# A change to a kernel

A Trainium2 kernel in raw Bass. Each change is traced through the code before it is run; then its result is given, and at the end why.

## The inputs

The reference program's inputs, by name, type and shape:

~~~text
x: float32 [4, 512, 512]
fside_BxSxS_0: float32 [4, 512, 512]
cond_512: float32 [4, 128]
L0_cond_w: float32 [512]
L0_cond_u: float32 [512]
L0_ffn_rms_weight: float32 [512]
L0_ffn_router_w: float32 [512, 8]
L0_ffn_w_gate: float32 [8, 512, 256]
L0_ffn_w_up: float32 [8, 512, 256]
L0_ffn_w_down: float32 [8, 256, 512]
L0_ffn_sw_gate: float32 [512, 256]
L0_ffn_sw_up: float32 [512, 256]
L0_ffn_sw_down: float32 [256, 512]
L1_cond_w: float32 [512]
L1_cond_u: float32 [512]
L1_ffn_gate_w: float32 [32, 512]
L1_ffn_w1: float32 [32, 512, 352]
L1_ffn_w2: float32 [32, 352, 512]
L1_ffn_w3: float32 [32, 512, 352]
L1_ffn_sw1: float32 [512, 704]
L1_ffn_sw2: float32 [704, 512]
L1_ffn_sw3: float32 [512, 704]
~~~

## The kernel

This version passes the check below. Parts that the changes do not touch are left out, as marked.

~~~python
from contextlib import ExitStack
import concourse.bass as bass
from concourse import mybir
P = 128
T = 2048
D = 512
NT = T // P
ROWS = T + 512
CAP = 512
F32 = mybir.dt.float32
F16 = mybir.dt.float16
I32 = mybir.dt.int32
# ... lines 13 to 26 left out
R0, S1, R1, NBLK = 16, 55, 87, 215
# ... lines 28 to 30 left out
def kind(n):
    if n < R0:
        return "shared", 0, n
    if n < S1:
        return "routed", 0, n - R0
# ... lines 36 to 38 left out
def finished(n):
    what, l, j = kind(n)
    if what == "shared" and l == 1:
        return S1 + j // 2, j % 2 == 0, j % 2 == 1
    return (n if n < S1 else n - 16), True, True
def xslot(n):
    what, l, j = kind(n)
# ... lines 46 to 73 left out
AHEAD_AT = (18432, 21504, 0, 24576, 3072)
# ... lines 75 to 81 left out
def stages():
    done = dict(load=0, hi=0, lo=0)
    def loads(n, upto):
        for _ in range(n):
# ... lines 86 to 89 left out
    def splits(n, low=True):
        for _ in range(n):
# ... lines 92 to 100 left out
    def weights(n, upto):
        for _ in range(n):
# ... lines 103 to 135 left out
            return
        half[0] += 1
        if second:
            yield from second_half(u)
            yield "k_out", u
            made.append(u)
        else:
            yield "k_fwd", u
            yield "k_bwd", u
    def after_half():
        u, second = divmod(half[0], 2)
        if second and raised[0] < u + 1 < 32:
            raised[0] = u + 1
            yield "k_exp", u + 1
    def block(n, what):
        yield what, n
    for s in range(15):
        now = [i for i in range(NT) if gate_step(i) == s]
        turned = [i for i in range(NT) if gate_step(i) + 1 == s]
        b = s - 7
        if s >= 14:
            yield from loads(2, 27)
        for g in range(2):
            if s == 4 * g + 10:
                yield "r_top", g
                yield "r_red", g
        for i in turned:
            yield "f_hi", i
        yield "k_fwd", s
        yield "k_exp", s + 1
        for i in now:
            yield "gate", i
        for i in now:
            yield "f_sq", i
        yield "k_bwd", s
        if s >= 1:
            yield "k_turn", s - 1
        for i in turned:
            yield "f_lo", i
            yield "row", i
            yield "x_turn", i
        for i in range(3, NT):
            if i < 14 and min(i + 2, 14) == s:
                yield "x_load", i
        for i in range(12):
            if min(i + 4, 14) == s:
                yield "f_tanh", i
        yield from second_half(s, low_half() if s >= 5 else ())
        if b >= 0:
            yield "gu_pe", b
        for i in turned:
            yield "f_turn", i
            yield "logit", i
        if b >= 0:
            yield "gu", b
        if b >= 1:
            yield "h_turn", b - 1
        for i in now:
            yield "f_var", i
        yield "k_out", s
        for g in range(2):
            if s == 4 * g + 10:
                yield "r_pos", g
                yield "r_wts", g
                yield "r_copy", g
        if s < 14:
            yield from loads(2, 27)
        if 8 <= s < 12:
            yield "w_load", AHEAD[s - 8]
        if s < 3:
            yield from splits(1)
        elif s >= 4:
            yield from splits(1, low=False)
        if b >= 2:
            yield "down", b - 2
        if b >= 1:
            yield "h_low", b - 1
        if s == 2:
            yield "dummies", 0
        if 3 <= s < 11:
# ... lines 216 to 221 stand in the diff
    def split_row(i):
        yield "f_hi", i
        yield "f_lo", i
        yield "row", i
    yield from loads(2, 27)
    yield "x_load", 14
    yield "f_hi", 9
    yield "k_fwd", 15
    yield "k_exp", 16
    yield "gate", 10
    yield "gate", 11
    yield "f_sq", 10
    yield "f_sq", 11
    yield "k_bwd", 15
    yield "k_turn", 14
    yield "f_turn", 9
    yield "f_lo", 9
    yield "row", 9
    yield "x_turn", 9
    yield "x_load", 15
    for i in range(12, 15):
        yield "f_tanh", i
    yield from second_half(15, late_piece())
    yield "gu_pe", 8
    yield "k_out", 15
    yield "gu", 8
    yield "f_tanh", 15
    yield "k_turn", 15
    yield "f_turn", 10
    yield "f_hi", 10
    yield "f_turn", 11
    yield "h_turn", 7
    yield "gate", 12
    yield "gate", 13
    yield "f_lo", 10
    yield "row", 10
    yield "x_turn", 10
    yield "f_sq", 12
    yield "f_sq", 13
# ... lines 261 to 266 stand in the diff
    yield "f_turn", 13
    yield "f_sq", 15
    yield "f_var", 12
    yield "f_var", 13
    yield "r_top", 2
    yield "r_red", 2
    yield "f_var", 14
    yield "f_var", 15
    yield "logit", 12
    yield "f_turn", 14
    yield "f_hi", 11
# ... lines 278 to 283 stand in the diff
    yield "row", 11
    yield "x_turn", 11
    yield "r_wts", 2
    yield "f_hi", 12
    yield "f_hi", 13
    yield "f_lo", 12
    yield "row", 12
# ... lines 291 to 296 stand in the diff
    yield from weights(1, 27)
    yield "r_top", 3
    yield "r_red", 3
    yield "f_lo", 13
    yield "row", 13
    yield "x_turn", 13
    yield "gu_pe", 9
    yield "r_pos", 3
    yield "r_copy", 3
    yield "gu", 9
    yield "h_turn", 8
    yield "down", 7
    yield "h_low", 8
    yield "r_count", 0
    yield "places0", 1
    yield from split_row(14)
    yield from weights(1, 27)
    yield "places0", 2
    yield from weights(1, 27)
    yield from split_row(15)
    yield "r_wts", 3
# ... lines 318 to 323 stand in the diff
    yield "h_turn", 9
    for j in range(3):
        yield "gather", R0 + j
    yield "down", 8
    yield "h_low", 9
    yield from weights(2, 27)
    for n in range(11, R0):
        yield "gu_pe", n
        if n == 11:
            yield "x_turn", 15
        yield from turn_made()
        yield from splits(1, low=False)
        yield from next_half()
        yield "gu", n
        yield from after_half()
        yield from low_half()
# ... lines 340 to 345 stand in the diff
    for n in (R0, R0 + 1):
        yield "x_turn", n
    for j in range(NB0 + 3):
        n = R0 + j
        if n + 3 < S1:
# ... lines 351 to 356 stand in the diff
        if j * 27 // 39 != (j - 1) * 27 // 39 or j >= 39:
            yield from next_half()
        if n - 1 < S1:
            yield "h_turn", n - 1
        if n < S1:
            yield "gu", n
        yield from after_half()
        if n - 2 < S1:
            yield "h_low", n - 2
        if 1 <= j:
            yield "down", n - 3
        if j in (20, 22, 24, 26):
            yield "w_load", 27 + (j - 20) // 2
        if j == 28:
            yield from loads(2, 51)
        if j in (36, 38):
            yield "w_load", 33 + (j - 36) // 2
    while half[0] < 64:
        yield from next_half()
        yield from after_half()
    yield from turn_made()
    for i in range(4):
        yield "y_load", i
# ... lines 380 to 385 stand in the diff
    def rows_of(s):
        if s < NT:
            yield "f_lo", NT + s
            yield "row", NT + s
            yield ("turn" if by_pe(S1 + s) else "x_turn"), S1 + s
    def shared(b, what):
        if 0 <= b < 32:
            yield what, S1 + b
    for s in range(18):
        f = NT + s
        if 1 <= s <= NT:
            yield "f_turn", f - 1
        if s < NT:
            yield "gate", f
            yield "f_hi", f
        if s < 3 or s >= NT:
            yield from rows_of(s)
        if s + 2 < NT:
            yield "pick", s + 2
        if s < 8:
            yield "k_back", s + 8
        for h in (0, 1):
            slot = 2 * s + h
            b = BLOCK_AT.get(slot, -9)
            yield from shared(b, "gu_pe")
            if b >= 0:
                yield from shared(b - 1, "h_turn")
            yield from shared(b, "gu")
            if h == 0 and 3 <= s < NT:
                yield from rows_of(s)
                yield from splits(2 if s in (5, 9) else 1)
            if h == 1 and s % 4 == 1 and s > 1:
                yield "r_pos", 4 + s // 4 - 1
                yield "r_copy", 4 + s // 4 - 1
            elif h == 1 and 1 <= s <= NT:
                yield "logit", f - 1
            for g in range(3):
                if 0 <= slot - 2 - 2 * (4 * g + 6) < 6:
                    yield "hot_pe", 6 * g + slot - 2 - 2 * (4 * g + 6)
            if b >= 0:
                yield from shared(b - 2, "down")
            if h == 1 and s % 4 == 1 and 1 < s <= NT:
                yield "logit", f - 1
            if h == 0 and 4 <= s + 2 < NT:
                yield "y_load", s + 2
            if h == 1 and s + 1 < NT:
                yield "x_sum", s + 1
                yield "f_tanh", f + 1
            for g in range(4):
                if h == 1 and s == 4 * g + 4:
                    yield "r_top", 4 + g
                if h == 0 and s == 4 * g + 5:
                    yield "r_mask", 4 + g
                    yield "r_red", 4 + g
                if h == 1 and s == 4 * g + 5:
                    yield "r_slot", g
                if h == 0 and s == 4 * g + 6:
                    yield "r_wts", 4 + g
                    yield "r_place", g
                if g < 3 and 0 <= slot - 2 * (4 * g + 6) < 6:
                    yield "hot", 6 * g + slot - 2 * (4 * g + 6)
        if 1 <= s < 3:
            yield from splits(1)
        yield from loads(2, 51)
    yield "r_place", 3
    yield from loads(5, 56)
    yield "r_wts", 7
    yield from shared(29, "gu_pe")
    yield from shared(28, "h_turn")
    yield from shared(29, "gu")
    yield from shared(27, "down")
    yield "hot", 18
    yield "hot", 19
    yield from shared(30, "gu_pe")
    yield from shared(29, "h_turn")
    yield "hot_pe", 18
    yield "hot", 20
    yield from shared(30, "gu")
    yield "hot_pe", 19
    yield from shared(28, "down")
# ... lines 466 to 468 left out
    yield from shared(31, "gu_pe")
    yield from shared(30, "h_turn")
# ... lines 471 to 478 left out
    yield from shared(29, "down")
    yield from shared(31, "h_turn")
    yield from shared(30, "down")
    yield from shared(31, "down")
    def turn(n, pe):
        if n < NBLK and by_pe(xslot(n)) == pe:
            yield ("turn" if pe else "x_turn"), xslot(n)
# ... lines 486 to 496 left out
    for n in (R1, R1 + 1):
        yield from turn(n, True)
        yield "weight", n
        yield "gather", n + 4
    for p in range(PAIRS + 1):
# ... lines 502 to 505 left out
        yield from turn(n + 4, False)
        yield from turn(n + 5, False)
        yield from tile_in(3 * p - 1, "f_split")
        yield from tile_in(3 * p, "f_gu")
        if p == 0:
            yield from turn(R1 + 2, True)
        if p >= 1:
            yield "down", n - 2
        yield from pair_weights(p)
        yield from tile_in(3 * p + 1, "f_gu")
        if p == 0:
            yield from turn(R1 + 3, True)
# ... lines 518 to 521 left out
        yield from turn(n + 4, True)
        yield from tile_in(3 * p + 2, "f_gu")
        yield from turn(n + 5, True)
# ... lines 525 to 527 left out
        if p >= 1:
            yield "down", n - 1
# ... lines 530 to 533 left out
def outputs():
    had, out = {}, []
    for n in range(NBLK):
        o, _, last = finished(n)
        if last:
            how = "add" if n >= R1 or n < R0 else "store"
# ... lines 540 to 543 left out
def build(nc, xtok, fT, cst, svec, cond, rout, gatew, W0, W1, Y1):
    with ExitStack() as ctx:
        ctx.enter_context(nc.allow_low_precision(reason="sums of at most 16 ones are exact in float16"))
        def sb(name, shape, dt=F32):
            return ctx.enter_context(nc.sbuf_tensor(name, shape, dt))
        def sem(name):
            return ctx.enter_context(nc.semaphore(name))
# ... lines 551 to 556 left out
        psG = [[ctx.enter_context(nc.psum_tensor(f"psG{a}{c}", [P, 512], F32)) for c in range(2)] for a in range(2)]
        psX = ctx.enter_context(nc.psum_tensor("psX", [P, 512], F32))
        psH = ctx.enter_context(nc.psum_tensor("psH", [P, 512], F32))
        psO = [ctx.enter_context(nc.psum_tensor(f"psO{a}", [P, 512], F32)) for a in range(2)]
        C = sb("C", [P, 528])
        ident, iota, U32f, dconst, tid = C[:, 0:128], C[:, 128:256], C[:, 256:384], C[:, 384:512], C[:, 512:528]
        iota16 = sb("iota16", [P, 128], F16)
        U16 = sb("U16", [P, 128], F16)
        ones16 = sb("ones16", [P, 128], F16)
        ident16 = sb("ident16", [P, 128], F16)
# ... lines 567 to 575 left out
        Whi = sb("Whi", [P, 9 * 3072], F16)
        Wlo = sb("Wlo", [P, 9 * 3072], F16)
# ... lines 578 to 590 left out
        XSall = sb("XSp", [P, 4, 2, 512], F16)
        XSmore = KW[:, :].bitcast(F16).rearrange("p (z x c) -> p z x c", z=4, x=2)
        XSp = [XSall[:, i, :, :] for i in range(4)] + [XSmore[:, i, :, :] for i in range(4)]
        XG = [sb(f"XG{i}", [P, D + 32]) for i in range(3)]
# ... lines 595 to 600 left out
        HSall = sb("HS", [P, 1536], F16)
# ... lines 602 to 614 left out
        mask = sb("mask", [P, 4, 32], F16)
        mred = sb("mred", [P, 32], F16)
        macc = [sb(f"macc{i}", [P, 32], F16) for i in range(5)]
# ... lines 618 to 628 left out
        le = sb("le", [P, 39, 8], F16)
# ... lines 630 to 632 left out
        A0 = RT[0][:, :, :].rearrange("p q c -> p (q c)").bitcast(F16).rearrange("p (n c) -> p n c", n=32)
        B0 = RT[1][:, 0:2, :].rearrange("p q c -> p (q c)").bitcast(F16)[:, 0:32 * NB0].rearrange("p (n j) -> p n j", n=32)
# ... lines 635 to 642 left out
        FS = [RT[1][:, :, :].rearrange("p q c -> p (q c)").bitcast(F16)[:, i * 1536:i * 1536 + 1536].rearrange(
# ... lines 644 to 670 left out
        r_sub, r_ex, r_et, r_mask, r_wd, r_red, r_pos, r_posr, r_hot, r_tab, r_idx, r_cnt, r_cni, r_exp, r_wk, r_sl = (
            sem(n) for n in ("r_sub", "r_ex", "r_et", "r_mask", "r_wd", "r_red", "r_pos", "r_posr", "r_hot", "r_tab",
                             "r_idx", "r_cnt", "r_cni", "r_exp", "r_wk", "r_sl"))
        v_link = sem("v_link")
        w_scl, w_hi, w_lov, w_lop = (sem(n) for n in ("w_scl", "w_hi", "w_lov", "w_lop"))
        b_turned, b_x, b_wsl, b_gu, b_tanh, b_sil, b_h, b_ht, b_hshi, b_sub, b_hslo, b_down, b_out0, b_outv, b_outa = (sem(n) for n in (
            "b_turned", "b_x", "b_wsl", "b_gu", "b_tanh", "b_sil", "b_h", "b_ht", "b_hshi", "b_sub", "b_hslo",
            "b_down", "b_out0", "b_outv", "b_outa"))
        b_clear, b_fgu, b_ftanh, b_fsil, b_fh, b_fhi, b_flo = (sem(n) for n in (
            "b_clear", "b_fgu", "b_ftanh", "b_fsil", "b_fh", "b_fhi", "b_flo"))
        V, A, G, S, M = nc.vector, nc.scalar, nc.gpsimd, nc.sync, nc.tensor
# ... lines 682 to 699 left out
        def staged(k):
            l, e, c0, cw, at, who = PIECES[k]
            if k in AHEAD:
                m = AHEAD.index(k)
                to = AHEAD_AT[m // 2]
                return (Whi, Wlo)[m % 2][:, to:to + 2 * cw].bitcast(F32), d_staged[m], 16
# ... lines 706 to 717 left out
        def bank(o):
            return 0 if S1 <= o < 71 else o % 2
        def shared_of(o):
            return o - S1 + 1
        def routed_of(o):
            return o - R0 + 1 if o < S1 else o - 71 + NB0 + 1
# ... lines 724 to 726 left out
        def place_of(z):
            if z < 11:
                return XSp[(z + 2) % 4][:, :, :].rearrange("p x c -> p (x c)")
            if z == 11:
                return RT[0][:, 3, :].bitcast(F16)
            if z < NT:
                return RT[1][:, z - 12, :].bitcast(F16)
            if z < S1:
                return XG[(z - R0) % 3][:, 0:512].bitcast(F16)
            if z < 71:
                return XG[2][:, 0:512].bitcast(F16)
            return XG1[(z - 71) % 4][:, 0:512].bitcast(F16)
        def gathered(eng, z):
            if z < S1:
                g = z - R0
# ... lines 742 to 767 left out
        def k_bank(n):
            return psX if n < KX else psG[0][1]
        def f_bank(f):
            return psG[0][1] if f < 11 or f in (12, 14) else psX
# ... lines 772 to 776 left out
        def h_bank(n):
            return psX if R0 - 1 <= n < S1 and n % 2 else psH
        def h_free(eng, n):
            count = n - 1 if R0 - 1 <= n < S1 else n
            if count >= 1:
                eng.wait_ge(b_hslo, count)
        def f_psum(t):
            return (psG[0][0], psG[0][1], psG[1][0], psG[1][1], psH)[t % 5]
        l_bank = [psG[1][1], psX]
# ... lines 786 to 790 left out
        def _(eng):
            def setup(_):
                for dst, src in ((C[:, :], cst), (sv[:, :], svec), (cnd[:, :, :], cond),
                                 (rw[0][:, :, :], rout), (rw[1][:, :, :], gatew)):
                    S.dma_start(dst, src).then_inc(d_const, 16)
            def dummies(_):
# ... lines 797 to 857 left out
            def w_load(k):
# ... lines 859 to 869 left out
                if k in AHEAD and l == 1:
                    eng.wait_ge(b_down, R0 + {24576: 0, 0: NT, 3072: 2 * NT}[AHEAD_AT[AHEAD.index(k) // 2]])
                at, there, count = staged(k)
                S.dma_start(at, WD[l][e][:, c0:c0 + cw]).then_inc(there, 16)
            def down(n):
                what, l, j = kind(n)
                o, first, last = finished(n)
# ... lines 877 to 883 left out
            def end(_):
# ... lines 885 to 887 left out
            mine = dict(setup=setup, dummies=dummies, first=first, k_load=k_load, k_store=k_store, k_back=k_back, x_load=x_load,
                        y_load=y_load, row=row, x_turn=x_turn, r_wts=r_wts, w_load=w_load, down=down,
# ... lines 890 to 894 left out
        def _(eng):
# ... lines 896 to 921 left out
            def gather(n):
# ... lines 923 to 931 left out
                if l == 0:
# ... lines 933 to 938 left out
                    to, there = XG[j % 3][:, 0:D], d_g[j % 3]
                else:
# ... lines 941 to 948 left out
                    to, there = XG1[j % 4], d_g1[j % 4]
                G.indirect_dma_start(
                    out=to, out_offset=None, in_=X[l][:, :],
                    in_offset=bass.IndirectOffsetOnAxis(ap=idx[l][:, j:j + 1], axis=0)).then_inc(there, 16)
            def down(n):
                what, l, j = kind(n)
                o, first, last = finished(n)
                if what == "shared" and l == 0:
                    eng.wait_ge(b_out0, n + 1)
# ... lines 958 to 981 left out
            mine = dict(k_mul=k_mul, k_num=k_num_, f_var=f_var_, w_lo=w_lo, gather=gather, pick=pick, down=down)
# ... lines 983 to 986 left out
        def _(eng):
            def setup(_):
# ... lines 989 to 1107 left out
            def turn(z):
                eng.wait_ge(b_turned, turns(z)[0])
                x_free(eng, ring_before(z))
                A.copy(XSp[ring(z)][:, :, :].rearrange("p x c -> p (x c)"), psX[:, :].bitcast(F16)).then_inc(b_x, 1)
            def gu(n):
                l, a = kind(n)[1], n % 2
                F = INNER[l]
# ... lines 1115 to 1117 left out
                A.activation(H32[a][:, 0:F], psG[a][0][:, 0:F], ACT.Tanh, scale=0.5 * UN).then_inc(b_tanh, 1)
            def h_turn(n):
# ... lines 1120 to 1129 left out
            def f_gu(t):
# ... lines 1131 to 1149 left out
            def h_low(n):
# ... lines 1151 to 1153 left out
            def down(n):
# ... lines 1155 to 1157 left out
                o, first, last = finished(n)
# ... lines 1159 to 1161 left out
                if what == "shared":
                    A.activation(OB[o % 4][:, :], psO[bank(o)][:, :], ACT.Copy, scale=UN).then_inc(b_out0, 1)
# ... lines 1164 to 1168 left out
                A.activation(OB[o % 4][:, :], psO[bank(o)][:, :], ACT.Copy, scale=scale).then_inc(b_outa, 1)
            mine = dict(setup=setup, k_exp=k_exp, k_fwd=k_fwd, k_turn=k_turn, f_tanh=f_tanh_, f_sq=f_sq_,
                        f_hi=f_hi_, f_turn=f_turn, r_top=r_top, w_hi=w_hi_, turn=turn, gu=gu, h_turn=h_turn,
                        f_gu=f_gu, f_split=f_split, h_low=h_low, down=down)
# ... lines 1173 to 1176 left out
        def _(eng):
# ... lines 1178 to 1182 left out
            def setup(_):
# ... lines 1184 to 1192 left out
                V.tensor_copy(ident16[:, :], ident)
# ... lines 1194 to 1428 left out
            def table0(_):
# ... lines 1430 to 1457 left out
            def table1(_):
                eng.wait_ge(r_tab, 1 + 24)
                rows(1, psO[1][:, 0:NB1], idt)
# ... lines 1461 to 1487 left out
            def clear(_):
# ... lines 1489 to 1491 left out
            def f_gu(t):
# ... lines 1493 to 1515 left out
            def gu(n):
                l, a = kind(n)[1], n % 2
                F = INNER[l]
                g, u = (psG[a][0][:, 0:F], psG[a][0][:, F:2 * F]) if l == 0 else (psG[a][0][:, 0:F], psG[a][1][:, 0:F])
# ... lines 1520 to 1525 left out
            def h_turn(n):
# ... lines 1527 to 1531 left out
            def down(n):
                what, l, j = kind(n)
                o, first, last = finished(n)
# ... lines 1535 to 1539 left out
                V.scalar_tensor_tensor(out=OB[o % 4][:, :], in0=psO[bank(o)][:, :], scalar=UN, in1=before[:, :],
                                       op0=ALU.mult, op1=ALU.add).then_inc(b_outv, 1)
            mine = dict(setup=setup, k_min=k_min_, k_fwd=k_fwd, k_bwd=k_bwd, k_den=k_den_, k_rec=k_rec_,
                        k_out=k_out_, x_sum=x_sum, gate=gate, f_var=f_var_, f_lo=f_lo_, logit=logit, r_top=r_top, r_red=r_red_, r_mask=r_mask_,
                        r_wts=r_wts, r_copy=r_copy, r_slot=r_slot, r_place=r_place, hot=hot, places0=places0, table0=table0, table1=table1, w_lo=w_lo, weight=weight, gu=gu,
                        clear=clear, f_gu=f_gu, f_split=f_split, h_turn=h_turn, down=down)
# ... lines 1546 to 1549 left out
        def _(eng):
            columns = {}
            seen = dict(logit=0, pos=0)
            def k_turn(n):
# ... lines 1554 to 1561 left out
                for q in range(4):
                    op = M.transpose(bank_[:, q * P:q * P + P], FN[n % 2][:, q * P:q * P + P], ident)
# ... lines 1564 to 1569 left out
            def f_turn(f):
# ... lines 1571 to 1580 left out
                for q in range(4):
                    op = M.transpose(bx[:, q * P:q * P + P], XR[f % 6][:, q * P:q * P + P], ident)
                op.then_inc(f_turned, 1)
            def logit(f):
# ... lines 1585 to 1590 left out
                for q in range(4):
                    op = M.matmul(l_bank[l][:, 0:E], f_room(f)[:, q * P:q * P + P], rw[l][:, q, :],
# ... lines 1593 to 1595 left out
            def r_pos_(g):
# ... lines 1597 to 1606 left out
                for q in range(4):
                    outp = psl[:, q * E:q * E + E]
                    op = M.matmul(outp, U16[:, :], mask[:, q, 0:E], start=True, stop=(q == 0 and b == 0))
                    for r in range(q):
                        op = M.matmul(outp, ones16[:, :], mask[:, r, 0:E], start=False, stop=(r == q - 1 and b == 0))
                    if b:
                        op = M.matmul(outp, ones16[:, :], macc[b][:, 0:E], start=False, stop=True)
                op.then_inc(r_pos, 1)
                seen["pos"] += 1
            def hot_pe(h):
# ... lines 1617 to 1620 left out
                for r in range(4):
                    op = M.matmul(psO[1][:, 0:NB1], A16[:, r, :], B16[:, r, 0:NB1], start=(h == 0 and r == 0),
                                  stop=(h == 23 and r == 3))
                op.then_inc(r_tab, 1)
            def r_count(_):
                logits_free()
                eng.wait_ge(r_red, 4)
                M.matmul(l_bank[0][:, 0:8], ones16[:, :], macc[4][:, 0:8], start=True, stop=True).then_inc(r_cnt, 1)
            def table0(_):
                logits_free()
                eng.wait_ge(r_hot, 1)
                for n in range(32):
                    op = M.matmul(l_bank[0][:, 0:NB0], A0[:, n, :], B0[:, n, :], start=(n == 0), stop=(n == 31))
                op.then_inc(r_tab, 1)
            def turn(z):
# ... lines 1636 to 1645 left out
                for q in range(8):
                    op = M.transpose(psX[:, :].bitcast(F16)[:, q * P:q * P + P], place_of(z)[:, q * P:q * P + P],
                                     ident16[:, :])
                op.then_inc(b_turned, 1)
            def gu_pe(n):
                what, l, j = kind(n)
                F, a = INNER[l], n % 2
                hx = XSp[ring(xslot(n))]
                x_there(eng, xslot(n))
                if n >= 2:
                    eng.wait_ge(b_h, n - 1)
                for k in last_pieces(n):
                    eng.wait_ge(*low(k))
                if n == R0:
                    eng.wait_ge(r_exp, 1)
                if n == S1:
                    eng.wait_ge(k_rt, 32)
                    eng.wait_ge(r_idx, 1)
                if what == "routed" and l == 0:
                    r = M.value_load(ebi[0:1, j:j + 1], min_val=0, max_val=7)
                    def w(half_, off, width):
                        return half_[:, bass.ds(r * 3072 + off, width)]
                else:
                    at = 8 * 3072 if l == 0 else place1(32 + j % 2 if what == "shared" else j // 4)
                    def w(half_, off, width):
                        return half_[:, at + off:at + off + width]
                columns[n] = w
                if l == 0:
                    outs = [(psG[a][0][:, 0:512], 0, 512)]
                else:
                    outs = [(psG[a][0][:, 0:F], 0, F), (psG[a][1][:, 0:F], F, F)]
                for q in range(4):
                    off = q * 2 * F
                    for x, half_ in ((0, Whi), (0, Wlo), (1, Whi)):
                        first, last = q == 0 and x == 0 and half_ is Whi, q == 3 and x == 1
                        for o, c, nn in outs:
                            op = M.matmul(o, hx[:, x, q * P:q * P + P], w(half_, off + c, nn), start=first, stop=last)
                op.then_inc(b_gu, 1)
            def f_gu(t):
                p, c = divmod(t, 3)
                n = R1 + 2 * p
                ps, s, at = f_psum(t), ring(xslot(n)), place1(p // 2)
                if c == 0:
                    for h in range(2):
                        x_there(eng, xslot(n + h))
                    for k in last_pieces(n):
                        eng.wait_ge(*low(k))
                if t == 0:
                    eng.wait_ge(b_h, R1)
                if t == 4:
                    eng.wait_ge(b_hslo, R1)
                if t >= 5:
                    eng.wait_ge(b_fh, t - 4)
                def x(which, q):
                    at = XSall if s < 4 else XSmore
                    return at[:, s % 4:s % 4 + 2, which, q * P:q * P + P]
                def sums(cols):
                    return ps[:, cols:cols + 256].rearrange("p (b c) -> p b c", b=2)
                for half_, off in ((0, (0, 128, 256)[c]), (1, (384, 512)[c] if c < 2 else None)):
                    if off is None:
                        break
                    for q in range(4):
                        to = at + spread(q * 640 + off)
                        for which, W in ((0, Whi), (1, Whi), (0, Wlo)):
                            op = M.matmul(sums(half_ * 256), W[:, to:to + P], x(which, q),
                                          start=(q == 0 and which == 0 and W is Whi), stop=(q == 3 and W is Wlo))
                if c == 2:
                    for q in range(4):
                        to = at + q * 1152 + 1024
                        for which in range(2):
                            op = M.matmul(sums(256), Whi[:, to:to + P], x(which, q),
                                          start=(q == 0 and which == 0), stop=(q == 3 and which == 1))
                op.then_inc(b_fgu, 1)
            def h_turn(n):
                a, bank_ = n % 2, h_bank(n)
                eng.wait_ge(b_h, n + 1)
                h_free(eng, n)
                if n == R0 - 1:
                    eng.wait_ge(f_ht, NT)
                if kind(n)[1] == 0:
                    for q in range(2):
                        op = M.matmul(bank_[:, q * P:q * P + P], H32[a][:, q * P:q * P + P], ident, is_transpose=True,
                                      start=(q == 0), stop=(q == 1))
                else:
# ... lines 1730 to 1735 stand in the diff
                if n == 0:
                    eng.wait_ge(s_c16, 1)
                M.matmul(h_bank(n)[:, 0:w], ident16[:, :], hs(n)[:, 0, 0:w], start=False, stop=True,
                         skip_group_check=True).then_inc(b_sub, 1)
            def down(n):
                what, l, j = kind(n)
                NK = NKS[l]
                o, first, last = finished(n)
                if n < R1:
                    eng.wait_ge(b_hslo, n + 1)
                else:
                    eng.wait_ge(b_flo, 3 * (j // 2) + 3)
                if first:
                    before = o - 1 if S1 < o < 71 or o == S1 else o - 2
                    if o == 71:
                        eng.wait_ge(r_idx, 2)
                    elif before >= 0 and (before < R0 or S1 <= before < 71):
                        if before < R0:
                            eng.wait_ge(b_out0, before + 1)
                        else:
                            eng.wait_ge(b_outv, shared_of(before))
                    elif before >= 0:
                        eng.wait_ge(b_outa, routed_of(before))
                off0 = 8 * INNER[l] if n < R1 else 2560
                def h(x, q):
                    if n >= R1:
                        return FS[j // 2 % 2][:, x, q, j % 2 * P:j % 2 * P + P]
                    return hs(n)[:, x, q * P:q * P + P]
                def w(half_, off):
                    if n >= R1:
                        to = place1(j // 4) + spread(off)
                        return half_[:, to:to + 512]
                    return columns[n](half_, off, 512)
                for q in range(NK):
                    for x, half_ in ((0, Whi), (0, Wlo), (1, Whi)):
                        op = M.matmul(psO[bank(o)][:, :], h(x, q), w(half_, off0 + q * 512),
                                      start=(q == 0 and x == 0 and half_ is Whi and first),
                                      stop=(q == NK - 1 and x == 1 and last))
# ... lines 1774 to 1780 stand in the diff
def kernel(**inputs):
    import numpy as np
    import concourse.bacc as bacc
    from concourse.bass_utils import run_bass_kernel_spmd
    f = {k: np.asarray(v) for k, v in inputs.items()}
    x = np.ascontiguousarray(f["x"].reshape(2048, 512))
    fT = np.ascontiguousarray(f["fside_BxSxS_0"].reshape(2048, 512).T)
    cst = np.zeros((128, 528), np.float32)
    p = np.arange(128)
    cst[:, 0:128] = np.eye(128)
    cst[:, 128:256] = p[None, :]
    cst[:, 256:384] = p[:, None] < p[None, :]
    cst[:, 384:512] = 2049 + 128 * (p[None, :] % 4) + p[:, None]
    cst[:, 512:528] = 128 * np.arange(16)[None, :] + p[:, None] + 1
    def cols(v):
        return v.reshape(4, 128).T
    svec = np.ascontiguousarray(np.concatenate(
        [cols(f[n]) for n in ("L0_cond_w", "L1_cond_w", "L0_cond_u", "L1_cond_u", "L0_ffn_rms_weight")], axis=1))
    cond = np.ascontiguousarray(np.broadcast_to(f["cond_512"][None], (128, 4, 128)))
    rout = np.ascontiguousarray(f["L0_ffn_router_w"].reshape(4, 128, 8).transpose(1, 0, 2))
    gatew = np.ascontiguousarray(f["L1_ffn_gate_w"].T.reshape(4, 128, 32).transpose(1, 0, 2))
    def pack(gate, up, downw, nk):
        e, _, F = gate.shape
        gu = np.concatenate([gate, up], axis=2).reshape(e, 4, 128, 2 * F).transpose(0, 2, 1, 3).reshape(e, 128, 8 * F)
        dp = np.zeros((e, nk * 128, 512), np.float32)
        dp[:, :F] = downw
        dp = dp.reshape(e, nk, 128, 512).transpose(0, 2, 1, 3).reshape(e, 128, nk * 512)
        return np.ascontiguousarray(np.concatenate([gu, dp], axis=2))
    W0 = pack(np.concatenate([f["L0_ffn_w_gate"], f["L0_ffn_sw_gate"][None]]),
              np.concatenate([f["L0_ffn_w_up"], f["L0_ffn_sw_up"][None]]),
              np.concatenate([f["L0_ffn_w_down"], f["L0_ffn_sw_down"][None]]), 2)
    def halves(a):
        return a.reshape(512, 2, 352).transpose(1, 0, 2)
    W1 = pack(np.concatenate([f["L1_ffn_w1"], halves(f["L1_ffn_sw1"])]),
              np.concatenate([f["L1_ffn_w3"], halves(f["L1_ffn_sw3"])]),
              np.concatenate([f["L1_ffn_w2"], f["L1_ffn_sw2"].reshape(2, 352, 512)]), 3)
    order = np.concatenate([np.arange(352), np.arange(672, 704), np.arange(352, 608)])
    gu = W1[0:32, :, 0:2816].reshape(32, 128, 4, 704)
    main = np.concatenate([gu[:, :, :, order].reshape(32, 128, 2560), W1[0:32, :, 2816:]], axis=2)
    W1[0:32] = np.concatenate([main.reshape(32, 128, 4, 1024), gu[:, :, :, 608:672]], axis=3).reshape(32, 128, 4352)
    nc = bacc.Bacc("TRN2", target_bir_lowering=False, num_devices=1)
    arrays, args = {}, []
    for name, a in (("x", x), ("fT", fT), ("cst", cst), ("svec", svec), ("cond", cond),
                    ("rout", rout), ("gatew", gatew), ("W0", W0), ("W1", W1)):
        arrays[name] = a
        args.append(nc.dram_tensor(name, list(a.shape), mybir.dt.from_np(a.dtype), kind="ExternalInput").ap())
    out = nc.dram_tensor("out", [ROWS, D], F32, kind="ExternalOutput").ap()
    build(nc, *args, out)
    r = run_bass_kernel_spmd(nc, [arrays], core_ids=[0])
    return r.results[0]["out"][:2048].reshape(4, 512, 512)
~~~

## The check

Each version is built for the chip and then run in the instruction-level simulator with its race detector on. The run must end, and the outputs must be finite and agree with the reference within bounds. A version can fail by a data race, a semaphore race, a deadlock, NaN or inf, wrong values, a read of memory that it has not written, or a refusal by the build. The simulator fills memory that was never written with NaN and refuses most reads of bytes that still belong to an earlier tile. The race detector takes semaphore waits and drains, with what follows from them, as order. Queue order serves between TensorE's matmuls and transposes, except in the row-tile case below; on another engine it does not order a compute instruction's write after an earlier compute instruction's read, whatever the distance. It also counts as data races, when nothing orders them, two engines on one PSUM bank and 32-partition quadrant, reads included; two matmuls from different row tiles of one tiling mode into one bank and quadrant; and two Pool instructions in which different Q7 cores both read or both write the same 16 partitions, the cores being counted from each operand's start partition. A wait on an engine's compute instruction covers its earlier compute instructions. Most reads of SBUF or PSUM bytes last written under another tensor's name are refused, padding included.

## Change 1, to the kernel above

~~~diff
--- before.py
+++ after.py
@@ -216,6 +216,7 @@
             yield "first", s - 3
     def late_piece():
         yield from low_half()
+        yield "keep", 14
         yield "logit", 9
         yield "f_var", 10
         yield "f_var", 11
@@ -261,6 +262,7 @@
     yield "gate", 14
     yield "gate", 15
     yield "logit", 10
+    yield "keep", 6
     yield "logit", 11
     yield "f_turn", 12
     yield "f_sq", 14
@@ -278,6 +280,7 @@
     yield from weights(1, 27)
     yield "r_pos", 2
     yield "r_copy", 2
+    yield "keep", 2
     yield "logit", 13
     yield "f_turn", 15
     yield "f_lo", 11
@@ -291,6 +294,7 @@
     yield "x_turn", 12
     yield "logit", 14
     yield "places0", 0
+    yield "keep", 8
     yield "logit", 15
     yield "down", 6
     yield "h_low", 7
@@ -318,6 +322,7 @@
     yield "places0", 3
     yield "gu_pe", 10
     yield "x_turn", 14
+    yield "keep", 60
     yield "table0", 0
     yield from weights(2, 27)
     yield "gu", 10
@@ -340,6 +345,7 @@
         yield "h_turn", n - 1
         yield "down", n - 2
         if n < R0 - 1:
+            yield "keep", 26 if n == 11 else 12
             yield "h_low", n - 1
         yield from loads(2, 27)
     yield from low_half()
@@ -351,6 +357,8 @@
             yield "gather", n + 3
         if n + 2 < S1:
             yield "x_turn", n + 2
+        if n == R0:
+            yield "keep", 36
         if n < S1:
             yield "gu_pe", n
         yield from turn_made()
@@ -380,6 +388,7 @@
     for i in range(2):
         yield "pick", i
     yield from splits(8)
+    yield "keep", 86
     yield "x_sum", 0
     yield "f_tanh", NT
     BLOCK_AT = dict(zip([k for k in range(3, 36) if k not in (14, 22, 30, 32)], range(32)))
@@ -1730,6 +1739,9 @@
                     for q in range(3):
                         op = M.transpose(bank_[:, q * P:q * P + P], H32[a][:, q * P:q * P + P], ident)
                 op.then_inc(b_ht, 1)
+            def keep(n):
+                for _ in range(n):
+                    M.matmul(psG[1][1][:, 128:512], ident16[:, :], C[:, 0:192].bitcast(F16), start=True, stop=True)
             def h_low(n):
                 w = NKS[0] * P
                 eng.wait_ge(b_hshi, n + 1)
@@ -1774,7 +1786,7 @@
                 op.then_inc(b_down, 1)
             mine = dict(k_turn=k_turn, f_turn=f_turn, logit=logit, r_pos=r_pos_, hot_pe=hot_pe, r_count=r_count,
                         table0=table0,
-                        turn=turn, gu_pe=gu_pe, f_gu=f_gu, h_turn=h_turn, h_low=h_low, down=down)
+                        turn=turn, gu_pe=gu_pe, f_gu=f_gu, h_turn=h_turn, h_low=h_low, down=down, keep=keep)
             for what, n in stages():
                 if what in mine:
                     mine[what](n)
~~~

### Trace

1. The diff, hunk by hunk.
- `late_piece`: `"keep", 14` between `low_half()` and `"logit", 9`.
- `"keep", 6` between `"logit", 10` and `"logit", 11`.
- `"keep", 2` after `"r_pos", 2`, `"r_copy", 2` and before `"logit", 13`.
- `"keep", 8` between `"places0", 0` and `"logit", 15`; `"logit", 14` stands just before `places0`.
- `"keep", 60` after `"gu_pe", 10`, `"x_turn", 14` and before `"table0", 0`.
- `"keep", 26 if n == 11 else 12` in the loop over n = 11..15, under `n < R0 - 1`, so n = 11..14.
- `"keep", 36` once, at n = R0, before `gu_pe(16)`.
- `"keep", 86` after `splits(8)`, before layer 1's first blocks.
- The new TensorE function `keep(n)`: n matmuls into `psG[1][1][:, 128:512]`, stationary `ident16`, moving `C[:, 0:192].bitcast(F16)`, with no wait and no increment.
- `keep=keep` in TensorE's `mine`.

2. Are the operands legal? `C` is float32 `[P, 528]`; columns 0:192 read as float16 give 384 columns. The output is 512 - 128 = 384 float32 columns, inside one 2 KiB bank. `ident16` is `[P, 128]` float16, so the shape is K = 128, M = 128, N = 384. The moving operand matches in dtype. This closes.

3. Can the bit patterns make NaN? The identity's 1.0 is 0x3F800000, whose halves are 0x3F80 and 0. `iota` columns 0..63 hold small integers whose upper halves run from 0 to about 0x427C. No half reaches float16 exponent 31 (0x7C00). All values are finite and the product is not read.

4. Are `ident16` and `C` written before the first `keep`? `V.tensor_copy(ident16[:, :], ident)` is in VectorE's setup. TensorE's `h_low(0)` has `if n == 0: eng.wait_ge(s_c16, 1)`. Stage `h_low` for b - 1 = 0 comes at s = 8, and the first `keep` comes beside `second_half(15, ...)`. The order is therefore there, taking `s_c16` as its name says; the increment's line is left out. TensorE's transposes used `ident` in `C` even earlier.

5. Who else uses bank `psG[1][1]`? `l_bank = [psG[1][1], psX]`, so layer 0's logits go to `psG[1][1][:, 0:E]`. `r_count` writes `l_bank[0][:, 0:8]` and `table0` writes `l_bank[0][:, 0:NB0]`. Layer 1's `gu_pe` uses `psG[a][1]` for odd n, and `f_psum` includes it for R1 blocks. Layer 0's `gu_pe` writes `psG[a][0]` only.

6. Do the byte ranges overlap? The logits take columns 0:8 and `keep` takes 128:512, so the bytes are disjoint. That does not settle it. The Trainium skill's PSUM page says that TensorE writing while VectorE reads one bank × 32-partition quadrant is a collision even at disjoint columns. The check counts that pair as a data race unless it is ordered.

7. Does start=True in `keep` damage an open accumulation group? The `has_written` clear covers the whole bank. Each `logit(f)` runs its four q matmuls back to back on TensorE, and the same holds for `table0`'s 32. `keep` never falls inside such a group. A finished group's data stay, since only bits are cleared. No wrong value comes from this.

8. Stage `"keep", 6`. TensorE's stream there is `logit(10)`, six `keep` matmuls, `logit(11)`. No other stage lies between `"logit", 10` and `"keep", 6`. `logit(10)` does four matmuls into `l_bank[0][:, 0:E]`, with f = 10 below NT = 16 and so layer 0. VectorE's `mine` has `logit=logit`, and only VectorE and TensorE have that stage in the printed dicts, so VectorE is the one that takes the result from PSUM. VectorE's body is left out, but GpSimd and DMA cannot reach PSUM, and `logits_free()` in `r_count` and `table0` shows that the bank has a reader which a later TensorE write must await.

9. Could some wait place VectorE's read of logit 10 before the six matmuls? That read depends on `logit(10)`'s own matmuls, so only a TensorE wait after them could prove it finished. `keep` is `for _ in range(n): M.matmul(...)` with no `eng.wait_ge` and no `logits_free()`. A wait inside `logit(10)` comes before its matmuls and covers at most logit 9. A wait in `logit(11)` comes after the `keep` matmuls. So the VectorE read of all 128 partitions of `psG[1][1]` and the TensorE writes to the same bank have no order. VectorE may begin once logit 10 completes, while TensorE goes on with `keep`.

10. Could queue order help? Queue order serves between TensorE's matmuls and transposes; this pair is TensorE against VectorE. The finding stands.

11. Stage `"keep", 8`: `logit(14)`, then `"places0", 0`, which TensorE's `mine` lacks, then `keep`. VectorE's read of logit 14 is again unordered against eight writes, for the same reason.

12. Stages `"keep", 14` and `"keep", 2`. The last logits before them are 8 and 12. Other TensorE stages with waits lie between (`k_turn`, `f_turn`, `r_pos`). Several of those lines are left out, so coverage of the reads is not decided here.

13. Stage `"keep", 60` follows `r_count`, whose result in `l_bank[0]` is read by another engine. `h_turn(9)`'s `b_h` wait and `gu_pe(10)`'s `b_h >= 9` lie between; VectorE's stream places `places0` and `gu` around them. Probably covered, not proved.

14. Stages 26/12, 36 and 86. After `table0(0)` writes the bank, VectorE's `table0` reads it. By n = 11, `gu_pe(11)` has waited `b_h >= 10` and `h_turn(10)` `b_h >= 11`. VectorE's `gu(10)` is emitted after its `table0`, so these waits cover that read if the omitted body has it in that stage. At 86 layer 0's use of this bank is long past, and the first layer 1 `gu_pe` writes follow on TensorE itself.

15. Other outcomes. No semaphore is added or changed, so no deadlock and no semaphore race arises. Values are undisturbed, as step 7 shows. The risk is the bank conflict alone: certain by structure after logit 10 and after logit 14. The forecast is that the race detector will report TensorE's `keep` writes against VectorE's logit read in `psG[1][1]`, first at `keep` 6 if `keep` 14 is covered.

Verdict before the run: it fails with a data race (chance of passing: 6 in 100).

### Result

The version failed with a data race.

~~~text
PsumBankConflict: PSUM bank conflict (core 0): DVE READ(psG11) and the earlier PE WRITE(psG11) both use PSUM bank 3, partitions 0-31, and nothing orders them: the earlier instruction is PE instruction #321 and engine DVE is only synchronized with PE instructions through #298.
Prior Instruction I-12085 :  PE Matmult out=[dt.float32@psG11_set+128:[[512, 128], [1, 384]]] in=[dt.float16@C_set:[[1056, 128], [1, 384]], dt.float16@ident16_set:[[128, 128], [1, 128]]] start_tensor_calc=True stop_tensor_calc=True tile_size=(128, 128) tile_position=(0, 0) 
Current Instruction I-7861 : DVE TensorCopy wait:S[r_pos]>=2 out=[dt.float32@posb_set+32:[[128, 128], [1, 32]]] in=[dt.float32@psG11_set:[[512, 128], [1, 32]]]  update:S[r_posr]++1
~~~

## Trying a fix

VectorE's TensorCopy waits `r_pos >= 2`, copies 32 columns of `psG11` and raises `r_posr`: it is `r_copy(1)`, from s = 14. The earlier write is TensorE #321, a matmul from column 128, most likely of `"keep", 14`; VectorE is synchronized only through #298. The copy's wait covers `r_pos(1)`, not that later matmul, and `keep` waits for no reader. Step 12 left this case open; steps 8 to 11 give the same slip for logits. Step 13 is also wrong: `h_turn(9)` follows `"keep", 60`, so nothing printed covers the read of `r_count`. `keep` needs a bank whose readers are finished. The next block's `psG[a][0]` is one, guarded as in `gu_pe` by `b_h`; waiting for `r_hot` would instead hold `"keep", 60` back until `table0` could run.

~~~diff
--- before.py
+++ after.py
@@ -1741,6 +1741,8 @@
                 op.then_inc(b_ht, 1)
             def keep(n):
+                b = len(columns)
+                eng.wait_ge(b_h, b - 1)
                 for _ in range(n):
-                    M.matmul(psG[1][1][:, 128:512], ident16[:, :], C[:, 0:192].bitcast(F16), start=True, stop=True)
+                    M.matmul(psG[b % 2][0][:, 128:512], ident16[:, :], C[:, 0:192].bitcast(F16), start=True, stop=True)
             def h_low(n):
                 w = NKS[0] * P
~~~

`len(columns)` is the next block b, and `b_h >= b - 1` is the wait with which `gu_pe(b)` takes the same bank. `h_turn(b - 2)` already passed that count at every `keep` except 60, which waits for `gu(9)`, an earlier stage, so no deadlock is expected. `gu_pe(b)` then restarts the bank with start=True. The remaining risk is an unprinted use of `psG[0][0]` or `psG[1][0]` between blocks; it looks small. Chance of passing: 88 in 100.

The patched version passed the check.

The run confirms that the moved matmuls in `psG[b % 2][0]` build, order and compute cleanly under the check; the patched version was not run on a chip. The patch cures the fault and keeps every `keep`. It gives up the freedom of `"keep", 60` to run before `gu(9)` is finished. The absence of another user of these banks between blocks was a guess at left-out lines, and no stage's `keep` was tested alone.

## Why change 1 failed

The rule is one bank and 32-partition quadrant, whatever the columns; the check states it and the Trainium skill's PSUM page says the same. Before the change, `r_count` and `table0`, two of TensorE's writers of layer 0's logit bank, called `logits_free()` first; `keep` brought a writer without such a wait.

A run on a chip could go wrong: the skill reports `PSUM_COLLISION` and wrong read data for a TensorE write overlapping a VectorE read, disjoint columns included. Whether the two overlap in time here was not run.

The trace in hindsight. Steps 6, 9 and 10 decided it: a write without a wait against a VectorE read in one bank. The reader in the message is another one.

Step 5 lists the users of `l_bank[0]` without `r_pos`, whose result also lies in that bank. Its remark that layer 0's `gu_pe` writes `psG[a][0]` only points to the banks that the patched version uses.

Step 12 leaves the logit reads undecided, since a wait in `r_pos` may cover an earlier logit. It misses that `r_pos` itself puts a result in the bank: a wait before its own matmuls cannot cover the copy of that result by `r_copy`.

Step 13 is false: "`h_turn(9)`'s `b_h` wait" comes after `keep` 60, and `gu_pe(10)`'s `b_h >= 9` needs only `gu(8)`, emitted before `r_count`.

The runs do not say whether the read of logit 12 in step 12 was covered. Steps 8 to 11 rest partly on VectorE's omitted `logit` body, and the message does not name their pairs. Step 14 also leaned on an omitted body. The patched version takes every `keep` out of `psG[1][1]`, so none of these reads meets it there any more.

To carry over. When filler matmuls are added to a PSUM bank in use, list every read and write that other engines make in the same quadrants of that bank, not only those of the logits, and find for each the wait that orders it against the filler; disjoint columns do not help.
